# A change to a kernel

A Trainium2 kernel in Tile. Each change is traced through the code before it is run; then its result is given, and at the end why.

## The inputs

From the reference program:

~~~python
kernel_name = 'mk_macaron_d2_jaxref_r8_f4e529'
~~~

The reference program's inputs, by name, type and shape:

~~~text
L0_attn_x: float32 [8, 256, 128]
L0_attn_W_dq: float32 [128, 32]
L0_attn_W_uq: float32 [32, 128]
L0_attn_W_dkv: float32 [128, 32]
L0_attn_W_uk: float32 [32, 128]
L0_attn_W_uv: float32 [32, 128]
L0_attn_W_o: float32 [128, 128]
L0_ffn_norm_weight: float32 [128]
L0_ffn_router_weight: float32 [8, 128]
L0_ffn_gate_up_weight: float32 [8, 704, 128]
L0_ffn_down_weight: float32 [8, 128, 352]
L0_ffn_residual_alpha: float32 []
L1_attn_gate_W: float32 [1152, 128]
L1_attn_value_W: float32 [128, 128]
L1_attn_gamma: float32 [128]
L1_attn_beta: float32 [128]
L1_ffn_W_r: float32 [128, 128]
L1_ffn_W_k: float32 [128, 128]
L1_ffn_W_v: float32 [128, 128]
L1_ffn_mu_r: float32 [128]
L1_ffn_mu_k: float32 [128]
~~~

## The kernel

This version passes the check below.

~~~python
from contextlib import ExitStack
import concourse.bass as bass
import concourse.tile as tile
from concourse import mybir
from concourse.masks import make_identity
from concourse._compat import with_exitstack
F32 = mybir.dt.float32
BF16 = mybir.dt.bfloat16
AF = mybir.ActivationFunctionType
ALU = mybir.AluOpType
AX = mybir.AxisListType
PSUM = bass.MemoryType.PSUM
P = 128
NG = 4
GT = 4
S = 256
E = 8
HID = 352
CH = ((0, 128), (128, 128), (256, 96))
NH = 16
DK = 8
DC = 32
SHIFTS = (0, -32, -16, -4, -1, 1, 4, 16, 32)
PAD = 32
NEG = -1e30
LN_EPS = 1e-5
RMS_EPS = 1e-6
@with_exitstack
def tile_macaron(ctx: ExitStack, tc: tile.TileContext, a: dict, out: bass.AP):
    nc = tc.nc
    const = ctx.enter_context(tc.tile_pool(name="const", bufs=1))
    wk = ctx.enter_context(tc.tile_pool(name="wk", bufs=2))
    ps_tp = ctx.enter_context(tc.tile_pool(name="ps_tp", bufs=2, space=PSUM))
    def ctile(name, shape, dtype=F32):
        return const.tile(shape, dtype, tag=name, name=name)
    x = [ctile(f"x{g}", [P, GT, P]) for g in range(NG)]
    xv = a["x"].rearrange("(g t p) d -> g p t d", p=P, t=GT)
    nc.sync.dma_start(out=x[0], in_=xv[0])
    norm_w = ctile("norm_w", [P, 1])
    nc.scalar.dma_start(out=norm_w, in_=a["norm_w"])
    router = ctile("router", [P, E])
    nc.scalar.dma_start(out=router, in_=a["routerT"])
    ha = ctile("ha", [P, 1])
    nc.scalar.dma_start(out=ha, in_=a["alpha"].partition_broadcast(P))
    gu = [ctile(f"gu{e}", [P, 2 * HID]) for e in range(E)]
    dw = [ctile(f"dw{e}", [P, len(CH), P]) for e in range(E)]
    for e in range(E):
        nc.sync.dma_start(out=gu[e], in_=a["guT"][e])
        nc.scalar.dma_start(
            out=dw[e][:, 0:2, :], in_=a["dwT"][e, 0:256, :].rearrange("(c p) d -> p c d", p=P)
        )
        nc.scalar.dma_start(out=dw[e][0:96, 2, :], in_=a["dwT"][e, 256:352, :])
        if e < NG - 1:
            nc.sync.dma_start(out=x[e + 1], in_=xv[e + 1])
    wd = ctile("wd", [P, 2 * DC])
    nc.sync.dma_start(out=wd[:, 0:DC], in_=a["W_dq"])
    nc.sync.dma_start(out=wd[:, DC : 2 * DC], in_=a["W_dkv"])
    wu = ctile("wu", [2 * DC, P])
    nc.sync.dma_start(out=wu[0:DC, :], in_=a["W_uq"])
    nc.sync.dma_start(out=wu[DC : 2 * DC, :], in_=a["W_uk"])
    wuv = ctile("wuv", [2 * DC, P])
    nc.sync.dma_start(out=wuv[DC : 2 * DC, :], in_=a["W_uv"])
    wo = ctile("wo", [P, P])
    nc.sync.dma_start(out=wo, in_=a["W_o"])
    wr = ctile("wr", [P, P])
    nc.sync.dma_start(out=wr, in_=a["WrT"])
    wkk = ctile("wkk", [P, P])
    nc.sync.dma_start(out=wkk, in_=a["WkT"])
    wv = ctile("wv", [P, P])
    nc.sync.dma_start(out=wv, in_=a["WvT"])
    mu_r = ctile("mu_r", [P, 1])
    nc.sync.dma_start(out=mu_r, in_=a["mu_r"])
    mu_k = ctile("mu_k", [P, 1])
    nc.sync.dma_start(out=mu_k, in_=a["mu_k"])
    vw = ctile("vw", [P, P])
    nc.sync.dma_start(out=vw, in_=a["valueT"])
    gw = ctile("gw", [P, len(SHIFTS) * P])
    nc.sync.dma_start(out=gw, in_=a["gateT"])
    gamma = ctile("gamma", [P, P])
    nc.sync.dma_start(out=gamma, in_=a["gamma"].partition_broadcast(P))
    beta = ctile("beta", [P, P])
    nc.sync.dma_start(out=beta, in_=a["beta"].partition_broadcast(P))
    ident = ctile("ident", [P, P])
    make_identity(nc, ident)
    ident_b = ctile("ident_b", [P, P], BF16)
    nc.vector.tensor_copy(ident_b, ident)
    lower = ctile("lower", [P, E, E])
    nc.gpsimd.memset(lower, 1.0)
    nc.gpsimd.affine_select(
        out=lower, in_=lower, compare_op=ALU.is_gt, fill=0.0, base=0,
        pattern=[[1, E], [-1, E]], channel_multiplier=0,
    )
    mask_q = ctile("mask_q", [P, 4, P], BF16)
    nc.gpsimd.memset(mask_q, 0.0)
    nc.gpsimd.affine_select(
        out=mask_q, in_=mask_q, compare_op=ALU.is_ge, fill=NEG, base=0,
        pattern=[[0, 4], [-1, P]], channel_multiplier=1,
    )
    mask_k = ctile("mask_k", [P, 4, P], BF16)
    nc.gpsimd.memset(mask_k, 0.0)
    nc.gpsimd.affine_select(
        out=mask_k, in_=mask_k, compare_op=ALU.is_ge, fill=NEG, base=0,
        pattern=[[0, 4], [1, P]], channel_multiplier=-1,
    )
    onerow = ctile("onerow", [P, 1])
    nc.vector.tensor_reduce(
        out=onerow, in_=ident.rearrange("p (j r) -> p j r", r=32)[:, :, DK], axis=AX.X, op=ALU.add
    )
    nc.vector.tensor_scalar(ha, ha, -0.5, 2.0, ALU.max, ALU.min)
    nc.vector.tensor_scalar(ha, ha, 0.5, None, ALU.mult)
    wup = ctile("wup", [2 * DC, NH, 32])
    nc.gpsimd.memset(wup, 0.0)
    nc.vector.tensor_copy(wup[:, :, 0:DK], wu.rearrange("p (h d) -> p h d", d=DK))
    mpad = [[ctile(f"mpad{b}{q}", [P, 4, 4, 32]) for q in range(2)] for b in range(2)]
    for row in mpad:
        for m in row:
            nc.gpsimd.memset(m, 0.0)
    def stats(src, moe=False):
        st = wk.tile([P, GT, 6], F32, tag="st", name="st", bufs=3)
        mv = wk.tile([P, GT, 2], F32, tag="mv", name="mv", bufs=3)
        for t in range(GT):
            nc.vector.bn_stats(st[:, t, :], src[:, t, :])
        for t in range(GT):
            nc.vector.bn_aggr(mv[:, t, :], st[:, t, :])
        n = 2 if moe else 1
        vv = wk.tile([P, n, GT], F32, tag=f"vv{n}", name="vv", bufs=3)
        nc.vector.tensor_scalar(vv[:, 0, :], mv[:, :, 1], LN_EPS, None, ALU.add)
        if moe:
            nc.vector.tensor_scalar(
                vv[:, 1, :], mv[:, :, 1], 1.0 + RMS_EPS, LN_EPS * RMS_EPS, ALU.mult, ALU.add
            )
        sd = wk.tile([P, n, GT], F32, tag=f"sd{n}", name="sd", bufs=3)
        nc.scalar.activation(sd, vv, AF.Sqrt)
        rs = wk.tile([P, n, GT], F32, tag=f"rs{n}", name="rs", bufs=3)
        nc.vector.reciprocal(rs, sd)
        return mv, rs
    def normalise(dst, src, mv, rs, k=0):
        for t in range(GT):
            nc.vector.tensor_scalar(
                dst[:, t, :], src[:, t, :], mv[:, t, 0:1], rs[:, k, t : t + 1],
                ALU.subtract, ALU.mult,
            )
    def transposed(src, n=GT):
        pt = ps_tp.tile([P, GT, P], F32, tag="tp", name="pt")
        for t in range(n):
            nc.tensor.transpose(pt[:, t, :], src[:, t, :], ident)
        return pt
    def layer_norm_T(g):
        mv, rs = stats(x[g])
        y = wk.tile([P, GT, P], F32, tag="y", name="y")
        normalise(y, x[g], mv, rs)
        return transposed(y)
    def moe_prep(g):
        mv, rs = stats(x[g], moe=True)
        n = wk.tile([P, GT, P], F32, tag="n", name="n")
        normalise(n, x[g], mv, rs, 1)
        pt = transposed(n)
        nT = wk.tile([P, GT * P], F32, tag="nT", name="nT")
        nc.scalar.activation(nT, pt.rearrange("p t d -> p (t d)"), AF.Copy, scale=norm_w)
        y = wk.tile([P, GT, P], F32, tag="y", name="y")
        normalise(y, x[g], mv, rs, 0)
        nc.vector.scalar_tensor_tensor(x[g], y, 0.5, x[g], ALU.mult, ALU.add)
        pl = ps_tp.tile([P, GT, E], F32, tag="tp", name="pl")
        for t in range(GT):
            nc.tensor.matmul(
                pl[:, t, :], lhsT=nT[:, bass.ts(t, P)], rhs=router, start=True, stop=True
            )
        mx = wk.tile([P, GT, 1], F32, tag="mx", name="mx")
        nc.vector.tensor_reduce(out=mx, in_=pl, axis=AX.X, op=ALU.max)
        lg = wk.tile([P, GT, E], F32, tag="lg", name="lg")
        nc.vector.tensor_tensor(lg, pl, mx.to_broadcast([P, GT, E]), ALU.subtract)
        ex = wk.tile([P, GT, E], F32, tag="ex", name="ex")
        nc.scalar.activation(ex, lg, AF.Exp)
        shape = [P, GT, E, E]
        other = ex.unsqueeze(2).to_broadcast(shape)
        own = ex.unsqueeze(3).to_broadcast(shape)
        gt = wk.tile(shape, F32, tag="gt", name="gt")
        nc.vector.tensor_tensor(gt, other, own, ALU.is_gt)
        eq = wk.tile(shape, F32, tag="eq", name="eq")
        nc.vector.tensor_tensor(eq, other, own, ALU.is_equal)
        nc.vector.tensor_tensor(eq, eq, lower.unsqueeze(1).to_broadcast(shape), ALU.mult)
        nc.vector.tensor_tensor(gt, gt, eq, ALU.add)
        rank = wk.tile([P, GT, E], F32, tag="rank", name="rank")
        nc.vector.tensor_reduce(out=rank, in_=gt, axis=AX.X, op=ALU.add)
        top = wk.tile([P, GT, E], F32, tag="top", name="top")
        nc.vector.scalar_tensor_tensor(top, rank, 2.0, ex, ALU.is_lt, ALU.mult)
        sm = wk.tile([P, GT, 1], F32, tag="sm", name="sm")
        nc.vector.tensor_reduce(out=sm, in_=top, axis=AX.X, op=ALU.add)
        ri = wk.tile([P, GT, 1], F32, tag="ri", name="ri")
        nc.vector.reciprocal(ri, sm)
        nc.vector.tensor_scalar(ri, ri, ha, None, ALU.mult)
        comb = wk.tile([P, GT, E], F32, tag="comb", name="comb")
        nc.vector.tensor_tensor(comb, top, ri.to_broadcast([P, GT, E]), ALU.mult)
        return nT, comb
    def moe_body(g, prepared, ps):
        nT, comb = prepared
        def down(e, h):
            po = ps.tile([P, GT, P], F32, tag="dn", name="po", bufs=2)
            for t in range(GT):
                for c, (_, k) in enumerate(CH):
                    nc.tensor.matmul(
                        po[:, t, :], lhsT=h[:k, c, bass.ts(t, P)], rhs=dw[e][:k, c, :],
                        start=(c == 0), stop=(c == len(CH) - 1),
                    )
            for t in range(GT):
                nc.vector.scalar_tensor_tensor(
                    x[g][:, t, :], po[:, t, :], comb[:, t, e : e + 1], x[g][:, t, :],
                    ALU.mult, ALU.add,
                )
        before = None
        for e in range(E):
            h = wk.tile([P, len(CH), GT * P], F32, tag="w8", name="h")
            for c, (c0, k) in enumerate(CH):
                pg = ps.tile([P, GT * P], F32, tag="mm", name="pg", bufs=4)
                nc.tensor.matmul(
                    pg[:k, :], lhsT=gu[e][:, c0 : c0 + k], rhs=nT, start=True, stop=True
                )
                pu = ps.tile([P, GT * P], F32, tag="mm", name="pu", bufs=4)
                nc.tensor.matmul(
                    pu[:k, :], lhsT=gu[e][:, HID + c0 : HID + c0 + k], rhs=nT,
                    start=True, stop=True,
                )
                sg = wk.tile([P, GT * P], F32, tag="w1", name="sg", bufs=3)
                nc.scalar.activation(sg[:k, :], pg[:k, :], AF.Silu)
                nc.vector.tensor_tensor(h[:k, c, :], sg[:k, :], pu[:k, :], ALU.mult)
            if before is not None:
                down(*before)
            before = (e, h)
        down(*before)
    def attn_prep(g):
        pt = layer_norm_T(g)
        yT = wk.tile([P, GT * P], F32, tag="nT", name="yT")
        nc.scalar.copy(yT, pt.rearrange("p t d -> p (t d)"))
        return yT
    def attn_body(g, yT, ps):
        def proj():
            return ps_tp.tile([P, GT * P], F32, tag="tp", name="pj")
        pc = proj()
        nc.tensor.matmul(pc[: 2 * DC, :], lhsT=wd, rhs=yT, start=True, stop=True)
        cT = wk.tile([2 * DC, GT * P], F32, tag="cT", name="cT")
        nc.scalar.copy(cT, pc[: 2 * DC, :])
        qT = wk.tile([P, 4, GT * P], F32, tag="qT", name="qT")
        kT = wk.tile([P, 4, GT * P], F32, tag="kT", name="kT")
        for hg in range(4):
            pq = proj()
            nc.tensor.matmul(
                pq, lhsT=wup[0:DC, 4 * hg : 4 * hg + 4, :].rearrange("p j r -> p (j r)"),
                rhs=cT[0:DC, :], start=True, stop=True,
            )
            nc.scalar.copy(qT[:, hg, :], pq)
            pk = proj()
            nc.tensor.matmul(
                pk, lhsT=wup[DC : 2 * DC, 4 * hg : 4 * hg + 4, :].rearrange("p j r -> p (j r)"),
                rhs=cT[DC : 2 * DC, :], start=True, stop=True,
            )
            nc.vector.tensor_scalar(kT[:, hg, :], pk, onerow, None, ALU.add)
        va = wk.tile([P, GT, NH, 32], F32, tag="va", name="va")
        nc.gpsimd.memset(va[:, :, :, DK:32], 1.0)
        pv = proj()
        for t in range(GT):
            nc.tensor.matmul(
                pv[:, bass.ts(t, P)], lhsT=cT[DC : 2 * DC, bass.ts(t, P)],
                rhs=wuv[DC : 2 * DC, :], start=True, stop=True,
            )
        nc.vector.tensor_copy(
            va[:, :, :, 0:DK], pv.rearrange("p (t h d) -> p t h d", h=NH, d=DK)
        )
        def scores(jp, rows, rt, cols, ct, mask):
            sc = ps.tile([P, 2, 4, P], F32, tag="sc", name="sc", bufs=2)
            if mask is not None:
                for jj in range(2):
                    nc.tensor.matmul(sc[:, jj], lhsT=ident_b, rhs=mask, start=True, stop=False)
            for hg in range(4):
                for jj in range(2):
                    r = slice(32 * (2 * jp + jj), 32 * (2 * jp + jj) + 32)
                    nc.tensor.matmul(
                        sc[:, jj, hg, :],
                        lhsT=rows[r, hg, bass.ts(rt, P)], rhs=cols[r, hg, bass.ts(ct, P)],
                        start=(mask is None), stop=(mask is None or hg == 3),
                    )
            return sc
        def greatest(b):
            t0, t1 = 2 * b, 2 * b + 1
            m0, m1 = mpad[b]
            tmp = wk.tile([P, 2, 4, 4], F32, tag="mtmp", name="mtmp")
            for jp in range(2):
                js = slice(2 * jp, 2 * jp + 2)
                def take(dst, sc):
                    nc.vector.tensor_reduce(out=dst, in_=sc, axis=AX.X, op=ALU.max, negate=True)
                take(m0[:, :, js, DK].rearrange("p h j -> p j h"), scores(jp, qT, t0, kT, t0, mask_q))
                take(tmp[:, 0, js, :], scores(jp, qT, t1, kT, t0, None))
                take(tmp[:, 1, js, :], scores(jp, qT, t1, kT, t1, mask_q))
            nc.vector.tensor_tensor(
                m1[:, :, :, DK].rearrange("p h j -> p j h"), tmp[:, 0], tmp[:, 1], ALU.min
            )
            for h2 in range(2):
                pm = ps_tp.tile([P, 2, 2, P], F32, tag="tp", name="pm")
                for i in range(2):
                    for q in range(2):
                        nc.tensor.transpose(
                            pm[:, i, q, :],
                            mpad[b][q][:, 2 * h2 + i].rearrange("p j r -> p (j r)"), ident,
                        )
                dst = qT[:, 2 * h2 : 2 * h2 + 2, b * S : (b + 1) * S]
                nc.vector.tensor_tensor(
                    dst, dst, pm.rearrange("p i q n -> p i (q n)"), ALU.add
                )
        def attend(b):
            t0, t1 = 2 * b, 2 * b + 1
            po = ps.tile([P, 4, S], F32, tag="po", name="po", bufs=1)
            def probs(dst, jp, kt, qt, mask):
                sc = scores(jp, kT, kt, qT, qt, mask)
                nc.scalar.activation(dst, sc, AF.Exp, scale=DK ** -0.5)
            def values(jp, ep0, ep1):
                for hg in range(4):
                    for t, ep, q in ((t0, ep0, slice(0, S)), (t1, ep1, slice(P, S))):
                        for jj in range(2):
                            j = 2 * jp + jj
                            nc.tensor.matmul(
                                po[32 * j : 32 * j + 32, hg, q],
                                lhsT=va[:, t, 4 * hg + j, :], rhs=ep[:, jj, hg, :],
                                start=(t == t0), stop=(t == t1),
                            )
            waiting = None
            for jp in range(2):
                ep0 = wk.tile([P, 2, 4, S], F32, tag="w8", name="ep0")
                ep1 = wk.tile([P, 2, 4, P], F32, tag="ep1", name="ep1")
                probs(ep0[:, :, :, 0:P], jp, t0, t0, mask_k)
                probs(ep0[:, :, :, P:S], jp, t0, t1, None)
                if waiting is not None:
                    values(*waiting)
                probs(ep1, jp, t1, t1, mask_k)
                waiting = (jp, ep0, ep1)
            values(*waiting)
            av = wk.tile([P, 4, S], F32, tag="av", name="av")
            nc.scalar.copy(av[:, 0:2, :], po[:, 0:2, :])
            nc.vector.tensor_copy(av[:, 2:4, :], po[:, 2:4, :])
            return av
        def project(b, av):
            o = wk.tile([P, 2, P], F32, tag="o", name="o")
            for q in range(2):
                pa = transposed(av[:, :, bass.ts(q, P)]).rearrange("p h (j r) -> p h j r", r=32)
                ri = wk.tile([P, 4, 4, 1], F32, tag="rden", name="rden")
                nc.vector.reciprocal(ri, pa[:, :, :, DK : DK + 1])
                nc.vector.tensor_tensor(
                    o[:, q, :].rearrange("p (h j d) -> p h j d", h=4, d=DK), pa[:, :, :, 0:DK],
                    ri.to_broadcast([P, 4, 4, DK]), ALU.mult,
                )
            pt = transposed(o, 2)
            oT = wk.tile([P, 2, P], F32, tag="oT", name="oT")
            nc.scalar.copy(oT, pt[:, 0:2, :])
            pr = ps_tp.tile([P, 2, P], F32, tag="tp", name="pr")
            for q in range(2):
                nc.tensor.matmul(pr[:, q, :], lhsT=oT[:, q, :], rhs=wo, start=True, stop=True)
            dst = x[g][:, 2 * b : 2 * b + 2, :]
            nc.vector.tensor_tensor(dst, dst, pr, ALU.add)
        greatest(0)
        greatest(1)
        av0 = attend(0)
        av1 = attend(1)
        project(0, av0)
        project(1, av1)
    def mix_prep(g):
        pt = layer_norm_T(g)
        yT = wk.tile([P, 2, S + 1], F32, tag="w6", name="yTs")
        nc.gpsimd.memset(yT[:, :, 0:1], 0.0)
        nc.scalar.copy(yT[:, :, 1 : S + 1], pt.rearrange("p (b t) d -> p b (t d)", b=2))
        now, prev = yT[:, :, 1 : S + 1], yT[:, :, 0:S]
        df = wk.tile([P, 2, S], F32, tag="w5", name="df")
        nc.gpsimd.tensor_tensor(df, now, prev, ALU.subtract)
        xk = wk.tile([P, 2, S], F32, tag="xk", name="xk")
        nc.vector.scalar_tensor_tensor(xk, df, mu_k, prev, ALU.mult, ALU.add)
        xr = wk.tile([P, 2, S], F32, tag="xr", name="xr")
        nc.vector.scalar_tensor_tensor(xr, df, mu_r, prev, ALU.mult, ALU.add)
        return xk, xr
    def mix_body(g, prepared, ps):
        xk, xr = (t.rearrange("p b s -> p (b s)") for t in prepared)
        pk = ps.tile([P, GT * P], F32, tag="mm", name="pk", bufs=4)
        nc.tensor.matmul(pk, lhsT=wkk, rhs=xk, start=True, stop=True)
        pr = ps.tile([P, GT, P], F32, tag="mm", name="pr", bufs=4)
        for t in range(GT):
            nc.tensor.matmul(pr[:, t, :], lhsT=xr[:, bass.ts(t, P)], rhs=wr, start=True, stop=True)
        rk = wk.tile([P, GT * P], F32, tag="w1", name="rk", bufs=3)
        nc.scalar.activation(rk, pk, AF.Relu)
        ka = wk.tile([P, GT * P], F32, tag="w2", name="ka")
        nc.gpsimd.tensor_tensor(ka, rk, rk, ALU.mult)
        r = wk.tile([P, GT, P], F32, tag="w4", name="r")
        nc.scalar.activation(r, pr, AF.Sigmoid)
        pv = ps.tile([P, GT, P], F32, tag="dn", name="pv", bufs=2)
        for t in range(GT):
            nc.tensor.matmul(pv[:, t, :], lhsT=ka[:, bass.ts(t, P)], rhs=wv, start=True, stop=True)
        rv = wk.tile([P, GT, P], F32, tag="w3", name="rv")
        nc.vector.scalar_tensor_tensor(rv, pv, 0.5, r, ALU.mult, ALU.mult)
        nc.gpsimd.tensor_tensor(x[g], x[g], rv, ALU.add)
    def mix_out(g, prepared, ps):
        mix_body(g, prepared, ps)
        nc.sync.dma_start(out=out.rearrange("(g t p) d -> g p t d", p=P, t=GT)[g], in_=x[g])
    def shift_prep(g):
        pt = layer_norm_T(g)
        yT = wk.tile([P, GT * P], F32, tag="nT", name="yT")
        nc.scalar.copy(yT, pt.rearrange("p t d -> p (t d)"))
        return yT
    def shift_body(g, yT, ps):
        pv = ps.tile([P, 2, S], F32, tag="mm", name="pv", bufs=4)
        nc.tensor.matmul(
            pv.rearrange("p b s -> p (b s)"), lhsT=vw, rhs=yT, start=True, stop=True
        )
        vT = wk.tile([P, 2, S + 2 * PAD], F32, tag="w6", name="vT")
        nc.scalar.copy(vT[:, :, PAD : PAD + S], pv)
        nc.scalar.copy(vT[:, :, 0:PAD], pv[:, :, S - PAD : S])
        nc.scalar.copy(vT[:, :, PAD + S : 2 * PAD + S], pv[:, :, 0:PAD])
        acc = {}
        for n, s in enumerate(SHIFTS):
            pg = ps.tile([P, 2, S], F32, tag="mm", name="pgt", bufs=4)
            nc.tensor.matmul(
                pg.rearrange("p b s -> p (b s)"), lhsT=gw[:, bass.ts(n, P)], rhs=yT,
                start=True, stop=True,
            )
            gs = wk.tile([P, 2, S], F32, tag="w1", name="gs", bufs=3)
            nc.scalar.activation(gs, pg, AF.Sigmoid)
            on = "gpsimd" if n % 3 == 1 else "vector"
            eng = getattr(nc, on)
            shifted = vT[:, :, PAD + s : PAD + s + S]
            if on not in acc:
                acc[on] = wk.tile([P, 2, S], F32, tag="w4" if on == "vector" else "w5", name=f"acc_{on}")
                eng.tensor_tensor(acc[on], gs, shifted, ALU.mult)
            else:
                pd = wk.tile([P, 2, S], F32, tag="w2" if on == "vector" else "w3", name=f"pd_{on}")
                eng.tensor_tensor(pd, gs, shifted, ALU.mult)
                eng.tensor_tensor(acc[on], acc[on], pd, ALU.add)
        nc.vector.tensor_tensor(acc["vector"], acc["vector"], acc["gpsimd"], ALU.add)
        po = ps.tile([P, GT, P], F32, tag="dn", name="po", bufs=2)
        flat = acc["vector"].rearrange("p b s -> p (b s)")
        for t in range(GT):
            nc.tensor.transpose(po[:, t, :], flat[:, bass.ts(t, P)], ident)
        mv, rs = stats(po)
        z = wk.tile([P, GT, P], F32, tag="y", name="z")
        normalise(z, po, mv, rs)
        shape = [P, GT, P]
        nc.gpsimd.tensor_tensor(x[g], x[g], beta.unsqueeze(1).to_broadcast(shape), ALU.add)
        nc.vector.tensor_tensor(z, z, gamma.unsqueeze(1).to_broadcast(shape), ALU.mult)
        nc.vector.tensor_tensor(x[g], x[g], z, ALU.add)
    stages = [
        (moe_prep, moe_body),
        (attn_prep, attn_body),
        (moe_prep, moe_body),
        (mix_prep, mix_body),
        (shift_prep, shift_body),
        (mix_prep, mix_out),
    ]
    todo = [(s, g) for s in range(len(stages)) for g in range(NG)]
    ready = stages[0][0](0)
    pool = None
    for i, (s, g) in enumerate(todo):
        now = ready
        if i + 1 < len(todo):
            s1, g1 = todo[i + 1]
            ready = stages[s1][0](g1)
        if g == 0 and s in (0, 1, 2):
            if pool is not None:
                pool.close()
            pool = ExitStack()
            ps = pool.enter_context(tc.tile_pool(name=f"ps{s}", bufs=2, space=PSUM))
        stages[s][1](g, now, ps)
    pool.close()
def kernel(**inputs):
    import numpy as np
    import concourse.bacc as bacc
    from concourse.bass_utils import run_bass_kernel_spmd
    def given(name):
        return np.asarray(inputs[name])
    host = {
        "x": given("L0_attn_x").reshape(-1, P),
        "W_dq": given("L0_attn_W_dq"),
        "W_dkv": given("L0_attn_W_dkv"),
        "W_uq": given("L0_attn_W_uq"),
        "W_uk": given("L0_attn_W_uk"),
        "W_uv": given("L0_attn_W_uv"),
        "W_o": given("L0_attn_W_o"),
        "norm_w": given("L0_ffn_norm_weight").reshape(P, 1),
        "routerT": given("L0_ffn_router_weight").T,
        "guT": given("L0_ffn_gate_up_weight").transpose(0, 2, 1),
        "dwT": given("L0_ffn_down_weight").transpose(0, 2, 1),
        "alpha": given("L0_ffn_residual_alpha").reshape(1),
        "gateT": given("L1_attn_gate_W").T,
        "valueT": given("L1_attn_value_W").T,
        "gamma": given("L1_attn_gamma"),
        "beta": given("L1_attn_beta"),
        "WrT": given("L1_ffn_W_r").T,
        "WkT": given("L1_ffn_W_k").T,
        "WvT": given("L1_ffn_W_v").T,
        "mu_r": given("L1_ffn_mu_r").reshape(P, 1),
        "mu_k": given("L1_ffn_mu_k").reshape(P, 1),
    }
    nc = bacc.Bacc("TRN2", target_bir_lowering=False, num_devices=1)
    arrays, args = {}, {}
    for name, v in host.items():
        v = np.ascontiguousarray(v)
        arrays[f"in_{name}"] = v
        args[name] = nc.dram_tensor(
            f"in_{name}", v.shape, mybir.dt.from_np(v.dtype), kind="ExternalInput"
        ).ap()
    out = nc.dram_tensor("out_0", (NG * GT * P, P), F32, kind="ExternalOutput").ap()
    with tile.TileContext(nc) as tc:
        tile_macaron(tc, args, out)
    r = run_bass_kernel_spmd(nc, [arrays], core_ids=[0])
    return r.results[0]["out_0"].reshape(8, S, P)
~~~

## The check

Each version is built for the chip and then run in the instruction-level simulator with its race detector on. The run must end, and the outputs must be finite and agree with the reference within bounds. A version can fail by a data race, a semaphore race, a deadlock, NaN or inf, wrong values, a read of memory that it has not written, or a refusal by the build. The simulator fills memory that was never written with NaN and refuses most reads of bytes that still belong to an earlier tile. Tile gives a tile its slot at its first write; tiles of one tag take their slots in the order in which the code first writes them, while other ready work may be reordered; a deadlock over slots is found when the kernel is built.

## Change 1, to the kernel above

~~~diff
--- before.py
+++ after.py
@@ -6,17 +6,25 @@
 from concourse._compat import with_exitstack
 F32 = mybir.dt.float32
 BF16 = mybir.dt.bfloat16
+F16 = mybir.dt.float16
+I32 = mybir.dt.int32
+U32 = mybir.dt.uint32
 AF = mybir.ActivationFunctionType
 ALU = mybir.AluOpType
 AX = mybir.AxisListType
 PSUM = bass.MemoryType.PSUM
+DRAM = bass.MemoryType.DRAM
 P = 128
 NG = 4
 GT = 4
 S = 256
 E = 8
 HID = 352
-CH = ((0, 128), (128, 128), (256, 96))
+NT = NG * GT
+NS = 39
+HC = (0, 128, 224)
+FAR = 8192.0
+ROUND = float(3 * 2**22)
 NH = 16
 DK = 8
 DC = 32
@@ -31,6 +39,7 @@
     const = ctx.enter_context(tc.tile_pool(name="const", bufs=1))
     wk = ctx.enter_context(tc.tile_pool(name="wk", bufs=2))
     ps_tp = ctx.enter_context(tc.tile_pool(name="ps_tp", bufs=2, space=PSUM))
+    dram = ctx.enter_context(tc.tile_pool(name="dram", bufs=1, space=DRAM))
     def ctile(name, shape, dtype=F32):
         return const.tile(shape, dtype, tag=name, name=name)
     x = [ctile(f"x{g}", [P, GT, P]) for g in range(NG)]
@@ -42,16 +51,17 @@
     nc.scalar.dma_start(out=router, in_=a["routerT"])
     ha = ctile("ha", [P, 1])
     nc.scalar.dma_start(out=ha, in_=a["alpha"].partition_broadcast(P))
-    gu = [ctile(f"gu{e}", [P, 2 * HID]) for e in range(E)]
-    dw = [ctile(f"dw{e}", [P, len(CH), P]) for e in range(E)]
+    gu = ctile("gu", [P, E, 2 * HID])
+    dw = ctile("dw", [P, E, len(HC), P])
+    nc.gpsimd.memset(dw[0:32, :, 2, :], 0.0)
+    for g in range(1, NG):
+        nc.sync.dma_start(out=x[g], in_=xv[g])
     for e in range(E):
-        nc.sync.dma_start(out=gu[e], in_=a["guT"][e])
+        nc.sync.dma_start(out=gu[:, e, :], in_=a["guT"][e])
         nc.scalar.dma_start(
-            out=dw[e][:, 0:2, :], in_=a["dwT"][e, 0:256, :].rearrange("(c p) d -> p c d", p=P)
-        )
-        nc.scalar.dma_start(out=dw[e][0:96, 2, :], in_=a["dwT"][e, 256:352, :])
-        if e < NG - 1:
-            nc.sync.dma_start(out=x[e + 1], in_=xv[e + 1])
+            out=dw[:, e, 0:2, :], in_=a["dwT"][e, 0:256, :].rearrange("(c p) d -> p c d", p=P)
+        )
+        nc.scalar.dma_start(out=dw[32:P, e, 2, :], in_=a["dwT"][e, 256:352, :])
     wd = ctile("wd", [P, 2 * DC])
     nc.sync.dma_start(out=wd[:, 0:DC], in_=a["W_dq"])
     nc.sync.dma_start(out=wd[:, DC : 2 * DC], in_=a["W_dkv"])
@@ -84,12 +94,43 @@
     make_identity(nc, ident)
     ident_b = ctile("ident_b", [P, P], BF16)
     nc.vector.tensor_copy(ident_b, ident)
-    lower = ctile("lower", [P, E, E])
-    nc.gpsimd.memset(lower, 1.0)
+    before = ctile("before", [P, P], BF16)
+    nc.gpsimd.memset(before, 1.0)
     nc.gpsimd.affine_select(
-        out=lower, in_=lower, compare_op=ALU.is_gt, fill=0.0, base=0,
-        pattern=[[1, E], [-1, E]], channel_multiplier=0,
-    )
+        out=before, in_=before, compare_op=ALU.is_gt, fill=0.0, base=0,
+        pattern=[[1, P]], channel_multiplier=-1,
+    )
+    ones_b = ctile("ones_b", [P, P], BF16)
+    nc.gpsimd.memset(ones_b, 1.0)
+    same_e = ctile("same_e", [P, E], BF16)
+    with nc.allow_low_precision("zeros and ones"):
+        nc.vector.tensor_reduce(
+            out=same_e, in_=ident.rearrange("p (t e) -> p e t", e=E), axis=AX.X, op=ALU.add
+        )
+    earlier = ctile("earlier", [P, NT, E], BF16)
+    nc.gpsimd.tensor_copy(earlier, same_e.unsqueeze(1).to_broadcast([P, NT, E]))
+    nc.gpsimd.affine_select(
+        out=earlier, in_=earlier, compare_op=ALU.is_gt, fill=0.0, base=0,
+        pattern=[[E, NT], [0, E]], channel_multiplier=-1,
+    )
+    iota_r = ctile("iota_r", [P, P], F16)
+    nc.gpsimd.iota(
+        iota_r, pattern=[[1, P]], base=0, channel_multiplier=0, allow_small_or_imprecise_dtypes=True
+    )
+    iota_t = ctile("iota_t", [P, NS])
+    nc.gpsimd.iota(
+        iota_t, pattern=[[1, NS]], base=0, channel_multiplier=0, allow_small_or_imprecise_dtypes=True
+    )
+    iota_e = ctile("iota_e", [P, E])
+    nc.gpsimd.iota(
+        iota_e, pattern=[[1, E]], base=0, channel_multiplier=0, allow_small_or_imprecise_dtypes=True
+    )
+    tok1 = ctile("tok1", [P, NT])
+    nc.gpsimd.iota(
+        tok1, pattern=[[P, NT]], base=1, channel_multiplier=1, allow_small_or_imprecise_dtypes=True
+    )
+    one8 = ctile("one8", [P, E])
+    nc.vector.memset(one8, 1.0)
     mask_q = ctile("mask_q", [P, 4, P], BF16)
     nc.gpsimd.memset(mask_q, 0.0)
     nc.gpsimd.affine_select(
@@ -150,10 +191,13 @@
         y = wk.tile([P, GT, P], F32, tag="y", name="y")
         normalise(y, x[g], mv, rs)
         return transposed(y)
-    def moe_prep(g):
+    def moe_route(g, r):
         mv, rs = stats(x[g], moe=True)
         n = wk.tile([P, GT, P], F32, tag="n", name="n")
         normalise(n, x[g], mv, rs, 1)
+        nc.sync.dma_start(
+            out=r["rows"].rearrange("(g t p) d -> g p t d", p=P, t=GT)[g], in_=n
+        )
         pt = transposed(n)
         nT = wk.tile([P, GT * P], F32, tag="nT", name="nT")
         nc.scalar.activation(nT, pt.rearrange("p t d -> p (t d)"), AF.Copy, scale=norm_w)
@@ -171,62 +215,195 @@
         nc.vector.tensor_tensor(lg, pl, mx.to_broadcast([P, GT, E]), ALU.subtract)
         ex = wk.tile([P, GT, E], F32, tag="ex", name="ex")
         nc.scalar.activation(ex, lg, AF.Exp)
-        shape = [P, GT, E, E]
-        other = ex.unsqueeze(2).to_broadcast(shape)
-        own = ex.unsqueeze(3).to_broadcast(shape)
-        gt = wk.tile(shape, F32, tag="gt", name="gt")
-        nc.vector.tensor_tensor(gt, other, own, ALU.is_gt)
-        eq = wk.tile(shape, F32, tag="eq", name="eq")
-        nc.vector.tensor_tensor(eq, other, own, ALU.is_equal)
-        nc.vector.tensor_tensor(eq, eq, lower.unsqueeze(1).to_broadcast(shape), ALU.mult)
-        nc.vector.tensor_tensor(gt, gt, eq, ALU.add)
-        rank = wk.tile([P, GT, E], F32, tag="rank", name="rank")
-        nc.vector.tensor_reduce(out=rank, in_=gt, axis=AX.X, op=ALU.add)
-        top = wk.tile([P, GT, E], F32, tag="top", name="top")
-        nc.vector.scalar_tensor_tensor(top, rank, 2.0, ex, ALU.is_lt, ALU.mult)
-        sm = wk.tile([P, GT, 1], F32, tag="sm", name="sm")
-        nc.vector.tensor_reduce(out=sm, in_=top, axis=AX.X, op=ALU.add)
-        ri = wk.tile([P, GT, 1], F32, tag="ri", name="ri")
+        for t in range(GT):
+            i = GT * g + t
+            nc.vector.max(r["top"][:, i, :], ex[:, t, :])
+            nc.vector.max_index(r["which"][:, i, :], r["top"][:, i, :], ex[:, t, :])
+    def moe_plan(r, ps):
+        top, which = r["top"], r["which"]
+        sm = wk.tile([P, NT, 1], F32, tag="sm", name="sm")
+        nc.vector.tensor_tensor(sm, top[:, :, 0:1], top[:, :, 1:2], ALU.add)
+        ri = wk.tile([P, NT, 1], F32, tag="ri", name="ri")
         nc.vector.reciprocal(ri, sm)
         nc.vector.tensor_scalar(ri, ri, ha, None, ALU.mult)
-        comb = wk.tile([P, GT, E], F32, tag="comb", name="comb")
-        nc.vector.tensor_tensor(comb, top, ri.to_broadcast([P, GT, E]), ALU.mult)
-        return nT, comb
-    def moe_body(g, prepared, ps):
-        nT, comb = prepared
-        def down(e, h):
-            po = ps.tile([P, GT, P], F32, tag="dn", name="po", bufs=2)
-            for t in range(GT):
-                for c, (_, k) in enumerate(CH):
-                    nc.tensor.matmul(
-                        po[:, t, :], lhsT=h[:k, c, bass.ts(t, P)], rhs=dw[e][:k, c, :],
-                        start=(c == 0), stop=(c == len(CH) - 1),
-                    )
+        nc.vector.tensor_tensor(r["w"], top[:, :, 0:2], ri.to_broadcast([P, NT, 2]), ALU.mult)
+        wf = wk.tile([P, 2, NT, 1], F32, tag="wf", name="wf")
+        nc.vector.tensor_copy(wf, which[:, :, 0:2].rearrange("p t c -> p c t").unsqueeze(3))
+        shape = [P, 2, NT, E]
+        oh = wk.tile(shape, F32, tag="oh", name="oh")
+        nc.vector.tensor_tensor(
+            oh, wf.to_broadcast(shape), iota_e.unsqueeze(1).unsqueeze(1).to_broadcast(shape),
+            ALU.is_equal,
+        )
+        m = wk.tile([P, NT * E], BF16, tag="m", name="m")
+        nc.vector.tensor_tensor(
+            m.rearrange("p (t e) -> p t e", e=E), oh[:, 0], oh[:, 1], ALU.add
+        )
+        pc = ps_tp.tile([P, P], F32, tag="tp", name="pc")
+        nc.tensor.matmul(pc, lhsT=m, rhs=ones_b, start=True, stop=True)
+        sums = wk.tile([P, P], BF16, tag="sums", name="sums")
+        nc.scalar.copy(sums, pc)
+        pn = ps_tp.tile([P, E], F32, tag="tp", name="pn")
+        nc.tensor.matmul(pn, lhsT=sums, rhs=same_e, start=True, stop=True)
+        pp = ps.tile([P, NT, E], F32, tag="dn", name="pp", bufs=1)
+        flat = pp.rearrange("p t e -> p (t e)")
+        nc.tensor.matmul(flat, lhsT=before, rhs=m, start=True, stop=False)
+        nc.tensor.matmul(
+            flat, lhsT=sums, rhs=earlier.rearrange("p t e -> p (t e)"), start=False, stop=True
+        )
+        nt = wk.tile([P, E], F32, tag="nt", name="nt")
+        nc.vector.tensor_scalar(nt, pn, 63.5, 1.0 / P, ALU.add, ALU.mult)
+        nc.vector.tensor_scalar(nt, nt, ROUND, ROUND, ALU.add, ALU.subtract)
+        end = wk.tile([P, E], F32, tag="end", name="end")
+        nc.vector.tensor_tensor_scan(end, one8, nt, 0.0, ALU.mult, ALU.add)
+        base = wk.tile([P, E], F32, tag="base", name="base")
+        nc.vector.tensor_tensor(base, end, nt, ALU.subtract)
+        nc.vector.tensor_scalar(base, base, float(P), None, ALU.mult)
+        le = wk.tile([1, NS, E - 1], F32, tag="le", name="le")
+        nc.vector.tensor_tensor(
+            le, iota_t[0:1, :].unsqueeze(2).to_broadcast([1, NS, E - 1]),
+            end[0:1, 0 : E - 1].unsqueeze(1).to_broadcast([1, NS, E - 1]), ALU.is_ge,
+        )
+        ef = wk.tile([1, NS], F32, tag="ef", name="ef")
+        nc.vector.tensor_reduce(out=ef, in_=le, axis=AX.X, op=ALU.add)
+        nc.vector.tensor_copy(r["expert"], ef)
+        slot = wk.tile([P, NT, E], F32, tag="slot", name="slot")
+        nc.vector.tensor_tensor(
+            slot, pp, base.unsqueeze(1).to_broadcast([P, NT, E]), ALU.add
+        )
+        nc.vector.tensor_tensor(
+            oh, oh, slot.unsqueeze(1).to_broadcast(shape), ALU.mult
+        )
+        s = wk.tile([P, 2 * NT], F32, tag="s", name="s")
+        nc.vector.tensor_reduce(
+            out=s, in_=oh.rearrange("p c t e -> p (c t) e"), axis=AX.X, op=ALU.add
+        )
+        tl = wk.tile([P, 2 * NT], F32, tag="tl", name="tl")
+        nc.vector.tensor_scalar(tl, s, -63.5, 1.0 / P, ALU.add, ALU.mult)
+        nc.vector.tensor_scalar(tl, tl, ROUND, ROUND, ALU.add, ALU.subtract)
+        row = wk.tile([P, 2 * NT], F32, tag="row", name="row")
+        nc.vector.scalar_tensor_tensor(row, tl, -float(P), s, ALU.mult, ALU.add)
+        pi = ps.tile([P, 2, NS], F32, tag="h", name="pi", bufs=1)
+        for c in range(2):
+            for t in range(NT):
+                i = NT * c + t
+                at = wk.tile([P, P], F16, tag="at", name="at", bufs=3)
+                nc.vector.tensor_scalar(at, iota_r, row[:, i : i + 1], None, ALU.is_equal)
+                val = wk.tile([P, NS], F16, tag="val", name="val", bufs=3)
+                nc.vector.tensor_scalar(
+                    val, iota_t, tl[:, i : i + 1], tok1[:, t : t + 1], ALU.is_equal, ALU.mult
+                )
+                nc.tensor.matmul(
+                    pi[:, c, :], lhsT=at, rhs=val, start=(t == 0), stop=(t == NT - 1)
+                )
+        both = wk.tile([P, NS], F32, tag="both", name="both")
+        nc.vector.tensor_reduce(
+            out=both, in_=pi.rearrange("p c s -> p s c"), axis=AX.X, op=ALU.add
+        )
+        nc.vector.tensor_scalar(r["take"], both, -1.0, 0.0, ALU.add, ALU.max)
+        second = wk.tile([P, NS], F32, tag="second", name="second")
+        nc.vector.tensor_scalar(second, pi[:, 1, :], 0.0, float(NT * P), ALU.is_gt, ALU.mult)
+        none = wk.tile([P, NS], F32, tag="none", name="none")
+        nc.vector.tensor_scalar(none, both, 0.0, FAR, ALU.is_equal, ALU.mult)
+        nc.vector.scalar_tensor_tensor(second, both, -1.0, second, ALU.add, ALU.add)
+        nc.vector.tensor_tensor(r["put"], second, none, ALU.add)
+    def moe_experts(r, ps):
+        held = {}
+        def fetch(b):
+            k = min(4, NS - 4 * b)
+            xs = wk.tile([P, GT, P], F32, tag="w1", name="xs", bufs=3)
+            for j in range(k):
+                i = 4 * b + j
+                nc.gpsimd.indirect_dma_start(
+                    out=xs[:, j, :], out_offset=None, in_=r["rows"],
+                    in_offset=bass.IndirectOffsetOnAxis(ap=r["take"][:, i : i + 1], axis=0),
+                )
+            pt = transposed(xs, k)
+            nT = wk.tile([P, GT * P], F32, tag="nT", name="nT")
+            nc.scalar.activation(
+                nT[:, : k * P], pt.rearrange("p t d -> p (t d)")[:, : k * P], AF.Copy, scale=norm_w
+            )
+            held[b] = nT
+        def up(i):
+            nT = held[i // 4][:, bass.ts(i % 4, P)]
+            e = nc.tensor.value_load(r["expert"][0:1, i : i + 1], min_val=0, max_val=E - 1)
+            w = gu[:, bass.ds(e, 1), :].rearrange("p o h -> p (o h)")
+            pg = ps.tile([P, HID], F32, tag="g", name="pg")
+            nc.tensor.matmul(pg, lhsT=nT, rhs=w[:, 0:HID], start=True, stop=True)
+            pu = ps.tile([P, HID], F32, tag="u", name="pu")
+            nc.tensor.matmul(pu, lhsT=nT, rhs=w[:, HID : 2 * HID], start=True, stop=True)
+            sg = wk.tile([P, HID], F32, tag="w3", name="sg")
+            nc.scalar.activation(sg, pg, AF.Silu)
+            h = wk.tile([P, HID], F32, tag="w4", name="h")
+            nc.vector.tensor_tensor(h, sg, pu, ALU.mult)
+            return e, h
+        def turn(e, h):
+            ph = ps.tile([P, len(HC), P], F32, tag="h", name="ph", bufs=1)
+            for c, c0 in enumerate(HC):
+                nc.tensor.transpose(ph[:, c, :], h[:, c0 : c0 + P], ident)
+            hT = wk.tile([P, len(HC), P], F32, tag="w5", name="hT")
+            nc.scalar.copy(hT, ph)
+            return e, hT
+        def down(i, e, hT):
+            po = ps.tile([P, P], F32, tag="dn", name="po", bufs=1)
+            w = dw[:, bass.ds(e, 1), :, :].rearrange("p o c d -> p (o c) d")
+            for c in range(len(HC)):
+                nc.tensor.matmul(
+                    po, lhsT=hT[:, c, :], rhs=w[:, c, :], start=(c == 0), stop=(c == len(HC) - 1)
+                )
+            ys = wk.tile([P, P], F32, tag="ys", name="ys", bufs=3)
+            nc.vector.tensor_copy(ys, po)
+            put = nc.gpsimd.indirect_dma_start(
+                out=r["back"], in_=ys, in_offset=None,
+                out_offset=bass.IndirectOffsetOnAxis(ap=r["put"][:, i : i + 1], axis=0),
+                bounds_check=2 * NT * P - 1, oob_is_err=False,
+            )
+            r["puts"].append(put)
+        fetch(0)
+        upped, turned = {}, {}
+        for i in range(NS + 2):
+            if i % 4 == 0 and i + 4 < NS:
+                fetch(i // 4 + 1)
+            if i < NS:
+                upped[i] = up(i)
+            if 0 <= i - 1 < NS:
+                turned[i - 1] = turn(*upped.pop(i - 1))
+            if i - 2 >= 0:
+                down(i - 2, *turned.pop(i - 2))
+    def moe_add(g, r):
+        src = r["back"].rearrange("(c g t p) d -> g c p t d", c=2, p=P, t=GT)
+        for c in range(2):
+            back = wk.tile([P, GT, P], F32, tag="w2", name="back")
+            load = nc.sync.dma_start(out=back, in_=src[g, c])
+            for put in r["puts"]:
+                tc.add_manual_dep(
+                    load.ins, put.ins.name,
+                    mybir.DependencyInfo(mybir.DependencyClass.Sync, mybir.DependencyReason.DATA),
+                    reason="rows of all tiles",
+                )
             for t in range(GT):
                 nc.vector.scalar_tensor_tensor(
-                    x[g][:, t, :], po[:, t, :], comb[:, t, e : e + 1], x[g][:, t, :],
+                    x[g][:, t, :], back[:, t, :], r["w"][:, GT * g + t, c : c + 1], x[g][:, t, :],
                     ALU.mult, ALU.add,
                 )
-        before = None
-        for e in range(E):
-            h = wk.tile([P, len(CH), GT * P], F32, tag="w8", name="h")
-            for c, (c0, k) in enumerate(CH):
-                pg = ps.tile([P, GT * P], F32, tag="mm", name="pg", bufs=4)
-                nc.tensor.matmul(
-                    pg[:k, :], lhsT=gu[e][:, c0 : c0 + k], rhs=nT, start=True, stop=True
-                )
-                pu = ps.tile([P, GT * P], F32, tag="mm", name="pu", bufs=4)
-                nc.tensor.matmul(
-                    pu[:k, :], lhsT=gu[e][:, HID + c0 : HID + c0 + k], rhs=nT,
-                    start=True, stop=True,
-                )
-                sg = wk.tile([P, GT * P], F32, tag="w1", name="sg", bufs=3)
-                nc.scalar.activation(sg[:k, :], pg[:k, :], AF.Silu)
-                nc.vector.tensor_tensor(h[:k, c, :], sg[:k, :], pu[:k, :], ALU.mult)
-            if before is not None:
-                down(*before)
-            before = (e, h)
-        down(*before)
+    def moe(n):
+        r = {
+            "puts": [],
+            "rows": dram.tile([NT * P, P], F32, name=f"rows{n}", tag=f"rows{n}"),
+            "back": dram.tile([2 * NT * P, P], F32, name=f"back{n}", tag=f"back{n}"),
+        }
+        for name, shape, dtype in (
+            ("top", [P, NT, 8], F32), ("which", [P, NT, 8], U32), ("w", [P, NT, 2], F32),
+            ("take", [P, NS], U32), ("put", [P, NS], U32), ("expert", [1, NS], I32),
+        ):
+            r[name] = ctile(f"{name}{n}", shape, dtype)
+        with tc.tile_pool(name=f"psm{n}", bufs=2, space=PSUM) as ps:
+            for g in range(NG):
+                moe_route(g, r)
+            moe_plan(r, ps)
+            moe_experts(r, ps)
+        for g in range(NG):
+            moe_add(g, r)
     def attn_prep(g):
         pt = layer_norm_T(g)
         yT = wk.tile([P, GT * P], F32, tag="nT", name="yT")
@@ -237,7 +414,7 @@
             return ps_tp.tile([P, GT * P], F32, tag="tp", name="pj")
         pc = proj()
         nc.tensor.matmul(pc[: 2 * DC, :], lhsT=wd, rhs=yT, start=True, stop=True)
-        cT = wk.tile([2 * DC, GT * P], F32, tag="cT", name="cT")
+        cT = wk.tile([2 * DC, GT * P], F32, tag="xk", name="cT")
         nc.scalar.copy(cT, pc[: 2 * DC, :])
         qT = wk.tile([P, 4, GT * P], F32, tag="qT", name="qT")
         kT = wk.tile([P, 4, GT * P], F32, tag="kT", name="kT")
@@ -254,7 +431,7 @@
                 rhs=cT[DC : 2 * DC, :], start=True, stop=True,
             )
             nc.vector.tensor_scalar(kT[:, hg, :], pk, onerow, None, ALU.add)
-        va = wk.tile([P, GT, NH, 32], F32, tag="va", name="va")
+        va = wk.tile([P, GT, NH, 32], F32, tag="va", name="va", bufs=1)
         nc.gpsimd.memset(va[:, :, :, DK:32], 1.0)
         pv = proj()
         for t in range(GT):
@@ -440,29 +617,20 @@
         nc.gpsimd.tensor_tensor(x[g], x[g], beta.unsqueeze(1).to_broadcast(shape), ALU.add)
         nc.vector.tensor_tensor(z, z, gamma.unsqueeze(1).to_broadcast(shape), ALU.mult)
         nc.vector.tensor_tensor(x[g], x[g], z, ALU.add)
-    stages = [
-        (moe_prep, moe_body),
-        (attn_prep, attn_body),
-        (moe_prep, moe_body),
-        (mix_prep, mix_body),
-        (shift_prep, shift_body),
-        (mix_prep, mix_out),
-    ]
-    todo = [(s, g) for s in range(len(stages)) for g in range(NG)]
-    ready = stages[0][0](0)
-    pool = None
-    for i, (s, g) in enumerate(todo):
-        now = ready
-        if i + 1 < len(todo):
-            s1, g1 = todo[i + 1]
-            ready = stages[s1][0](g1)
-        if g == 0 and s in (0, 1, 2):
-            if pool is not None:
-                pool.close()
-            pool = ExitStack()
-            ps = pool.enter_context(tc.tile_pool(name=f"ps{s}", bufs=2, space=PSUM))
-        stages[s][1](g, now, ps)
-    pool.close()
+    def stages(name, *parts):
+        todo = [(part, g) for part in parts for g in range(NG)]
+        with tc.tile_pool(name=name, bufs=2, space=PSUM) as ps:
+            ready = todo[0][0][0](0)
+            for i, ((_, body), g) in enumerate(todo):
+                now = ready
+                if i + 1 < len(todo):
+                    (prep, _), g1 = todo[i + 1]
+                    ready = prep(g1)
+                body(g, now, ps)
+    moe(0)
+    stages("psa", (attn_prep, attn_body))
+    moe(1)
+    stages("pst", (mix_prep, mix_body), (shift_prep, shift_body), (mix_prep, mix_out))
 def kernel(**inputs):
     import numpy as np
     import concourse.bacc as bacc
~~~

### Trace

1. Hunks in order.
- Constants: `CH` goes; `NT=16`, `NS=39`, `HC=(0,128,224)`, `FAR`, `ROUND` and dtypes arrive.
- A DRAM pool `dram` is opened.
- `gu`, `dw` become single tiles `[P,E,704]`, `[P,E,3,P]`; `dw[0:32,:,2,:]` is memset.
- `lower` is replaced by `before`, `ones_b`, `same_e`, `earlier`, four iotas and `one8`.
- `moe_prep` becomes `moe_route`, which also stores `n` to `rows` and takes `max`/`max_index`.
- `moe_body` becomes `moe_plan`, `moe_experts`, `moe_add` and `moe`.
- `cT` moves to tag `xk`; `va` gets `bufs=1`.
- The driver becomes `stages(...)` with pools `psm0`, `psa`, `psm1`, `pst`.

2. PSUM banks. `ps_tp` holds `tp` x 2 = 2 banks. In `psm{n}`: `dn` 1, `h` 1 (`ph` is 1536 B, `pi` 312 B), `g` 2 and `u` 2 (1408 B each), so 6. In `psa`: `sc` is 4096 B, 2 banks x 2 bufs, and `po` 2, so 6. In `pst`: `mm` 4, `dn` 2. Each total is 8, which is the limit.

3. SBUF per partition, with 32-byte rounding.
- const: x 8192, three small 96, gu 22528, dw 12288, weights through `mu_k` 3392, vw to ident_b 6912, new tables 1344, masks, onerow, wup and mpad 13344 less 1024 because onerow is 32: 2048+32+2048+8192=12320. Route tables 2 x 1632=3264. Sum 70336.
- wk: stats 960; y, n, nT 12288; mx, lg, ex 576; plan tiles about 10144 (`oh` 2048, `le` 2240, `slot` 1024, `at` 768, rest small); w1 6144; w2 to w5 16384; w6 5120; w8 16384; ys 1536; xk, xr 8192; qT, kT 32768; va 8192; mtmp to oT 20864. Sum 139552.
- Total 209888 B against about 208 KiB = 212992 B. It fits by about 3 KB, and the two hunks on `cT` and `va` are what make it fit.

4. `cT` in tag `xk`. Size 2048, like `xk`. Attention and mixing alternate only across stage groups, and `cT` dies in `attn_body`. With `va` at one buffer, group g+1's memset waits for the `values` matmuls of group g; these do not depend on anything of g+1's `attn_body`, so no cycle.

5. Third hidden chunk. `h[:, 224:352]` overlaps columns 224..255 of chunk two. `nc.gpsimd.memset(dw[0:32, :, 2, :], 0.0)` zeroes those weight rows and `dw[32:P, e, 2, :]` holds rows 256..351, 96 rows. All 128 rows are written; the repeats contribute zero.

6. Rank inside an expert. `before[p,r]` is 1 where r > p, so the first matmul into `flat` counts earlier tokens of the tile. `pc = m.T @ ones` gives counts of (t,e), at most 128, exact in BF16. `earlier[8t'+e', t, e]` keeps e'=e where 8t > p, hence t' < t. The second matmul has `start=False` and covers the same bank and columns, so it adds. `pn` gives the count of each expert in every partition.

7. Rounding. Count 0: 63.5/128=0.496 gives 0; 1: 0.504 gives 1; 128: 1.496 gives 1; 129: 1.504 gives 2. Adding `ROUND` rounds to an integer provided the intermediate is fp32; the Trainium skill gives VectorE compute as fp32. The floor form: s=127 gives 0, s=128 gives 1. Both hold.

8. Can 39 tiles be too few? 4096 assignments plus at most 8 x 127 padding is 5112, and 5112/128 = 39.9, so at most 39. `ef` counts `end[0..6] <= i`, at most 7, valid for unused tiles too.

9. Inverse table. `val` carries `tok1` up to 2048, exact in F16. `at` selects the row. `pi[:,0,:]` closes after 16 matmuls before `pi[:,1,:]` starts in the same bank; is the first group harmed? `start` clears bits, not data, and the first half is complete, so no. Each slot receives at most one token. Filled slots give `put = token + 2048*c`; empty ones give -1+8192=8191.

10. Does 8191 write out of bounds? `bounds_check=2 * NT * P - 1, oob_is_err=False` drops it. Empty `take` is max(-1,0)=0, a valid row, so no NaN enters the expert tile. Every (c, token) pair has a slot, so all 4096 rows of `back` are written before `back` is read.

11. Top two. `max` over eight values and `max_index` fill `top` and `which`; weights `w` use columns 0 and 1, the same normalised values as the removed rank code. Exact ties would rest on `max_index`, which seem unlikely in fp32 data. Gathered `n` is unscaled, and `scale=norm_w` is applied after the transpose, as in routing.

12. `moe_experts` by hand.
- `fetch(0)`; i=0 fetches 1 and runs `up(0)`; i=1 adds `turn(0)`; i=2 adds `down(0)`.
- i=32 fetches 9 with k=3; `xs[:,3,:]` is unwritten, but `transposed(xs, k)` and `nT[:, : k * P]` stop at 384 columns, and i=36..38 use quarters 0..2.
- i=39 and 40 drain `turn(38)`, `down(37)`, `down(38)`.
- `nT` has two slots: `fetch(2)` at i=4 takes batch 0's slot, last used by `up(3)` already issued in i=3. `h` at `up(2)` needs `turn(0)`, done in i=1. `hT` at `turn(2)`, in i=3, needs `down(0)` of i=2. `ph` and `po` with one buffer are evacuated by a copy that waits on nothing later. No slot cycle.

13. Dynamic weights. `value_load` sits on the tensor engine, whose matmuls use `e`; bounds 0..7 match the E dimension. Matmul `rhs` is 352 columns, below 512. `w` from `dw` merges a size-one dimension. All legal. Live registers stay at about three values.

14. DRAM order. `rows` is a DRAM tile written by four SP DMAs and read by gathers over the whole tile, so tracked dependencies cover it. `back`: 39 scatters, then eight loads. Could a load pass an early scatter? DMA completion is not ordered by queue, as the Trainium skill states. The loop over `r["puts"]` adds a `Sync` dependency from each load on every scatter; this closes it. The argument order `load.ins, put.ins.name` reads as the load depending on the named put. Scatter rows are mutually disjoint.

15. New operands. GpSimd touches only SBUF in its iotas, selects and memsets. `slot` and `second` have one PSUM input each. The BF16 reduce into `same_e` is inside `allow_low_precision`. `at` and `val` are F16 on both sides of the matmul. PSUM outputs are fp32.

16. Removed names. `CH`, `lower`, `moe_prep`, `moe_body` have no remaining use. `moe_add` gives `x[g]` both weighted terms before `attn_prep`.

17. Weighing. Arithmetic, slots and banks all close. The riskiest new access is the load of `back` after scattered writes, closed by `tc.add_manual_dep` over all puts; next are the narrow SBUF margin and builder rules for indirect DMAs. The forecast is that the version passes.

Verdict before the run: it passes the check (chance of passing: 70 in 100).

### Result

The version passed the check. It also gave the right result on a Trainium2 chip.

## Why change 1 passed

A near version produced NaN or inf:

~~~text
NonfiniteError: back0_188 has 2432 nan elements, 3.7109375%
~~~

From that version to this one:

~~~diff
--- before.py
+++ after.py
@@ -25,5 +25,5 @@
 HC = (0, 128, 224)
 FAR = 8192.0
-ROUND = float(2**23)
+ROUND = float(3 * 2**22)
 NH = 16
 DK = 8
~~~

The easiest break is the rounding that assigns a slot to a tile: `nc.vector.tensor_scalar(tl, tl, ROUND, ROUND, ALU.add, ALU.subtract)`. Its argument is (s - 63.5)/128, which is negative for s below 64. `ROUND = float(3 * 2**22)` is 12582912, between 2^23 and 2^24, where fp32 values are 1 apart on both sides, so s = 0..127 all give 0.

With `float(2**23)` a negative argument lands below 2^23, where the spacing is 0.5. For s = 0..31 the argument runs from -0.496 to -0.254 and becomes -0.5. No `iota_t` entry equals -0.5, so `val` is zero, the token is missing from `pi`, its slot gets `put` 8191, and the bounds check drops the scatter. Its row of `back` is never written.

The message fits: 2432 NaN elements are 19 rows of 128, and 2432 is 3.7109375% of 65536, the elements that one `[P, GT, P]` load reads from the DRAM tile `back0`. Up to 32 assignments are lost; that the rest fall in other loads is likely, not shown. The deciding rule is fp32 spacing, with VectorE's fp32 compute from the Trainium skill. `nt` was safe either way, its argument being at least 0.496.

The 39 `tc.add_manual_dep` edges per load order `back`; no run shows their removal.

The trace in hindsight. The forecast was right. Step 7 decided the arithmetic but closed too early: it tried s = 127 and 128 and counts 0, 1, 128 and 129, never s = 0, whose argument is -0.496, and did not ask on which side of a power of two the sum falls. Step 10 used that result for "all 4096 rows of `back` are written". The space total recounts to 209888 B. Step 11 on ties and step 13 on registers rested on a guess. The pass settles that the build accepts the indirect DMAs, dynamic weights and space; it does not settle exact ties, which no run shows.

To carry over. When a change rounds by adding and subtracting a large fp32 constant, test the most negative argument and check that the sum stays where the spacing is 1. Then follow a misrounded index to any buffer row that would stay unwritten.
